# A change to a kernel

A Trainium2 kernel in raw Bass. Each change is traced through the code before it is run; then its result is given, and at the end why.

## The inputs

From the reference program:

~~~python
kernel_name = 'mk_dlrm_tower_d1_rec_r8_51d1a9'
~~~

The reference program's inputs, by name, type and shape:

~~~text
dense_ctx: float32 [512, 16]
ids: int32 [512, 8]
tbl_0: float32 [1250, 1024]
tbl_1: float32 [1250, 1024]
tbl_2: float32 [1250, 1024]
tbl_3: float32 [1250, 1024]
tbl_4: float32 [12500, 1024]
tbl_5: float32 [1250, 1024]
tbl_6: float32 [1250, 1024]
tbl_7: float32 [1250, 1024]
W_top1: float32 [1040, 512]
b_top1: float32 [512]
W_top2: float32 [512, 256]
b_top2: float32 [256]
W_top3: float32 [256, 1]
L0_rec_Wn1: float32 [1024, 1024]
L0_rec_bn1: float32 [1024]
L0_rec_Wn2: float32 [1024, 1024]
L0_rec_bn2: float32 [1024]
L0_rec_Wa1: float32 [2048, 1024]
L0_rec_ba1: float32 [1024]
L0_rec_Wa2: float32 [1024, 1024]
L0_rec_ba2: float32 [1024]
L0_rec_Wo1: float32 [2048, 1024]
L0_rec_bo1: float32 [1024]
L0_rec_Wo2: float32 [1024, 1024]
L0_rec_bo2: float32 [1024]
L0_rec_not_idx: int32 [2]
L0_rec_and_pairs: int32 [2, 2]
L0_rec_or_pairs: int32 [1, 2]
~~~

## The kernel

This version passes the check below. Parts that the changes do not touch are left out, as marked.

~~~python
from contextlib import ExitStack
import concourse.bass as bass
from concourse import mybir
ALU = mybir.AluOpType
ACT = mybir.ActivationFunctionType
AX = mybir.AxisListType
F32 = mybir.dt.float32
F32R = mybir.dt.float32r
I32 = mybir.dt.int32
P = 128
B = 512
H = 1024
KT = H // P
BT = B // P
NF = 8
# ... lines 16 to 26 stand in the diff
U_N1, U_REST, U_SLOT = 8, 16, 24
# ... lines 28 to 43 stand in the diff
        used = [base]
        def place(name, shape, dt, at=None):
            size = 4
            for n in shape[1:]:
                size *= n
            if at is None:
                at = used[0]
                used[0] += (size + 31) // 32 * 32
            return nc.alloc_sbuf_tensor_at(name, shape, dt, offset=at)
        SPLIT = 2 * KT * B * 4
        area = [used[0] + i * SPLIT for i in range(4)]
        used[0] += 4 * SPLIT
        at_a, at_b, at_c, at_d = area
        xs = [place("x0_split", [P, 2, KT, B], F32R, at_a), place("x1_split", [P, 2, KT, B], F32R, at_b)]
        us = [place("u0_split", [P, 2, KT, B], F32R, at_c), place("u1_split", [P, 2, KT, B], F32R, at_d)]
        not_out = place("not_out", [P, 2, KT, B], F32, at_a)
        slot_split = [place("slot_even", [P, 2, KT, B], F32R, at_b), place("slot_odd", [P, 2, KT, B], F32R, at_c)]
        or_split = place("or_split", [P, 2, KT, B], F32R, at_a)
        and_split = place("and_split", [P, 2, KT, B], F32R, at_b)
        z_split = place("z_split", [P, 2, KT, B], F32R, at_c)
        rows1 = place("rows_input1", [P, BT, H], F32, at_d)
        partial = place("partial", [P, KT, B], F32, at_d)
        and_sum = place("and_sum", [P, KT, B], F32, at_d + SPLIT // 2)
        h1_split = place("h1_split", [P, 2, D1 // P, B], F32R, at_d)
        h2 = place("h2", [P, D2 // P, B], F32, at_d + SPLIT // 2)
        y = place("y", [1, B], F32, at_d + SPLIT // 2 + D2 // P * B * 4)
        at_rows = used[0]
# ... lines 71 to 78 stand in the diff
        ident = place("ident", [P, P], F32)
        vec = place("vec", [P, NV], F32)
        z_bias = place("z_bias", [P, KT], F32)
        ids_sb = place("ids_sb", [P, BT, NF], I32)
        fields_i = place("fields_i", [P, NSLOT], I32)
        fields_f = place("fields_f", [P, NSLOT], F32)
        field_no = place("field_no", [P, NF], F32)
# ... lines 86 to 100 stand in the diff
        w_row = place("w_row", [P, NF], F32)
        rest_row = place("rest_row", [P, BT, NF], F32)
        rest_idx = place("rest_idx", [P, BT, NF], I32)
        w_not = place("w_not", [P, 2, NF], F32)
        w_t = place("w_t", [P, 2], F32)
        not_same = place("not_same", [P, 1], F32)
# ... lines 107 to 109 left out
        acc = [ctx.enter_context(nc.psum_tensor(f"acc{i}", [P, B], F32)) for i in range(MB)]
        tps = [ctx.enter_context(nc.psum_tensor(f"tps{i}", [P, BT, P], F32)) for i in range(TB)]
        def sem(name):
            return ctx.enter_context(nc.semaphore(name))
        ids_in = sem("ids_in")
        vec_in = sem("vec_in")
        dense_in = sem("dense_in")
        raw_in = [sem(f"raw_in{i}") for i in range(RR)]
        w_hi = sem("w_hi")
        w_lo = sem("w_lo")
# ... lines 120 to 139 stand in the diff
        or_hi = sem("or_hi")
# ... lines 141 to 151 stand in the diff
            sp.dma_start(ids_sb[:], ids.rearrange("(t p) f -> p t f", p=P)).then_inc(ids_in, 16)
            sp.dma_start(fields_i[:], fields.partition_broadcast(P)).then_inc(ids_in, 16)
            def load(chunk, c, r, first=False):
                if not first:
                    sp.wait_ge(w_lo, c - 1)
# ... lines 157 to 162 stand in the diff
                    load(i * 2 + r, i * 2 + r, r)
            with sp.Fori(16, 40) as i:
                for r in range(RR):
                    load(i * 2 + (r - 16), i * 2 + r, r)
            for c in range(80, N_CHUNK):
                load(c - 16, c, c % RR)
            sp.wait_ge(y_set, 1)
            sp.dma_start(out.rearrange("b o -> o b"), y[:]).then_inc(stored, 16)
            sp.wait_ge(stored, 16)
        @block.gpsimd
        def _(pool):
# ... lines 174 to 179 stand in the diff
                               pattern=[[-1, P]], channel_multiplier=1).then_inc(consts_set, 1)
            def gather(dst, src, idx, landed):
                pool.indirect_dma_start(dst, None, src, bass.IndirectOffsetOnAxis(ap=idx, axis=0),
                                        bounds_check=src.shape[0] - 1, oob_is_err=False).then_inc(landed, 16)
# ... lines 184 to 190 stand in the diff
            pool.wait_ge(tr_done, KT)
            for n in range(BT * NF):
                r = n % REST_RING
                if n >= REST_RING:
                    pool.wait_ge(rest_summed, n - REST_RING + 1)
                gather(rest_ring[:, r, :], table, rest_idx[:, n // NF, n % NF:n % NF + 1], rest_in[r])
# ... lines 197 to 225 stand in the diff
                for n in ns:
                    if n >= TB:
                        pe.wait_ge(tr_free[n % TB], n // TB)
                    for t in range(BT):
                        src = rows[:, n // 4, t, n % 4 * P:(n % 4 + 1) * P] if n < KT else rows1[:, t, (n - KT) * P:(n - KT + 1) * P]
                        ins = pe.transpose(tps[n % TB][:, t, :], src, ident[:])
                    ins.then_inc(tr_done, 1)
            def rest_units(t):
                pe.wait_ge(rest_summed, NF * (t + 1))
                for q in range(2):
# ... lines 236 to 244 stand in the diff
                if k == 2:
                    pe.wait_ge(rows_in[1], 64)
                    input_units(range(4, 8))
                if k == 6:
                    pe.wait_ge(rows1_in, 64)
                    input_units(range(8, 12))
                pe.wait_ge(tr_free[k % TB], k // TB + 1)
                for g in range(2):
                    if k == 0:
                        pe.wait_ge(w_lo, g + 1)
                    ins = product(g, g, xs[0], k, k, k == 0, k == KT - 1)
                    if k == KT - 1:
                        ins.then_inc(mm_done, 1)
            input_units(range(12, 16))
            for g in range(2, 16):
                f, c = g % 4 // 2, g % 8 // 4 * 2 + g % 2
                if g in REST_TR:
                    rest_units(REST_TR.index(g))
                pe.wait_ge(w_lo, g // 8 * 4 + c + 1)
                if g >= MB:
                    pe.wait_ge(acc_free[g % MB], g // MB)
                for k in range(KT):
                    if g == 2:
                        pe.wait_ge(tr_free[k % TB], (KT + k) // TB + 1)
                    ins = product(g % MB, c, xs[f], k, k, k == 0, k == KT - 1)
                ins.then_inc(mm_done, 1)
            for g in range(16):
# ... lines 272 to 302 stand in the diff
                    for part, x in enumerate((and_split, or_split)):
                        w = 2 * u + part
                        pe.wait_ge(w_lo, hh * 8 + (C_L2 + w + 1))
                        for k in range(KT):
                            if part == 0 and k == 0:
                                pe.wait_ge(and_lo, KT)
                            if part == 1 and k in (0, KT - 1):
                                pe.wait_ge(acc_free[2 + k // (KT - 1)], S_L2 // MB)
                            ins = product(u, w % 4, x, k, k, part + k == 0, part == 1 and k == KT - 1)
                    ins.then_inc(mm_done, 1)
            for j in range(D1 // P):
                pe.wait_ge(w_lo, C_T1 + j + 1)
                pe.wait_ge(acc_free[j], (S_T1 + j) // 4)
                pe.wait_ge(acc_free[2], S_T1 // MB)
                for k in range(KT - 1):
                    product(j, j, z_split, k, k, k == 0, False)
            pe.wait_ge(dense_lo, 1)
# ... lines 320 to 329 stand in the diff
                pe.wait_ge(acc_free[k], S_T2 // MB)
                if k == 0:
                    pe.wait_ge(acc_free[1], S_T2 // MB)
                for j in range(D2 // P):
                    ins = product(j, C_T2 % WR, h1_split, k, j * K2 + k, k == 0, k == K2 - 1)
                    if k == K2 - 1:
                        ins.then_inc(mm_done, 1)
            pe.wait_ge(vec_in, 16)
            pe.wait_ge(acc_free[2], (S_T3) // 4)
            for k in range(D2 // P):
                pe.wait_ge(acc_free[k], S_T2 // MB + 1)
                ins = pe.matmul(acc[2][0:1, :], vec[:, V_W3 + k:V_W3 + k + 1], h2[:, k, :], start=k == 0, stop=k == D2 // P - 1)
            ins.then_inc(mm_done, 1)
        @block.scalar
        def _(act):
            def weights_hi(r, rw, landed, steps=None):
                act.wait_ge(raw_in[rw], landed)
                if steps is not None:
                    act.wait_ge(mm_done, steps)
                act.copy(w_split[:, r, 0, :], w_raw[:, rw, :]).then_inc(w_hi, 1)
            def chunk_hi(c, steps=None):
                weights_hi(c % WR, c % RR, 16 * (c // RR + 1), steps)
            def slot_chunk_hi(s, h):
                weights_hi((h + 3) % WR, (h + 3) % RR, s * 64 + 16 * ((C_PAIR + h + 3) // RR + 1),
# ... lines 354 to 359 stand in the diff
                act.wait_ge(tr_done, n + 1)
                operand_hi(xs[n // KT], n % KT)
                if n == KT - 1:
                    chunk_hi(2)
                    chunk_hi(3)
            act.wait_ge(vec_in, 16)
            def move_rest(t):
                for q in range(2):
                    n = U_REST + 2 * t + q
                    act.wait_ge(tr_done, n + 1)
                    act.copy(z_add[:, 4 * q:4 * q + 4, t * P:(t + 1) * P], tps[n % TB][:]).then_inc(tr_free[n % TB], 1)
            for g in range(16):
# ... lines 372 to 377 left out
                act.wait_ge(mm_done, g + 1)
                bias = vec[:, V_N1 + j:V_N1 + j + 1]
                act.activation(us[f][:, 0, j, :], acc[g % MB][:], ACT.Relu, bias=bias)
                act.activation(acc[g % MB][:], acc[g % MB][:], ACT.Relu, bias=bias).then_inc(hid_hi, 1)
            for g in range(16):
                u, f, j = g % 8, g % 4 // 2, g // 4 * 2 + g % 2
                if u in SPLIT_AT:
                    c = KT + g // 8 * 4 + SPLIT_AT[u]
                    chunk_hi(c, steps_of_not_chunk(c - WR))
                if S_N2 + g in REST_TR:
                    move_rest(REST_TR.index(S_N2 + g))
                act.wait_ge(mm_done, S_N2 + g + 1)
# ... lines 390 to 403 stand in the diff
            for i in range(2):
# ... lines 405 to 412 stand in the diff
            first_operand(4, V_O1)
            act.wait_ge(mm_done, S_PAIR + 5 * KT)
            act.wait_ge(acc_free[MB - 1], (S_PAIR + 4 * KT) // MB)
            for h in range(KT):
                if h < KT - 1:
                    slot_chunk_hi(5, h)
                act.copy(and_split[:, 0, h, :], and_sum[:, h, :]).then_inc(and_hi, 1)
                act.wait_ge(pair_in, 2 * KT + h + 1)
                act.activation(or_split[:, 0, h, :], acc[h % MB][:], ACT.Relu).then_inc(or_hi, 1)
            for j in range(KT):
                for c in (C_L2 + 2 + 2 * j, C_L2 + 3 + 2 * j):
# ... lines 424 to 430 stand in the diff
                chunk_hi(c, S_T1)
            chunk_hi(C_T2, S_T1 + 1)
            for j in range(D1 // P):
                act.wait_ge(mm_done, S_T1 + j + 1)
                bias = vec[:, V_T1 + j:V_T1 + j + 1]
                act.activation(h1_split[:, 0, j, :], acc[j][:], ACT.Relu, bias=bias)
                act.activation(acc[j][:], acc[j][:], ACT.Relu, bias=bias).then_inc(h1_hi, 1)
            for j in range(D2 // P):
                act.wait_ge(mm_done, S_T2 + j + 1)
                act.activation(h2[:, j, :], acc[j][:], ACT.Relu,
                               bias=vec[:, V_T2 + j:V_T2 + j + 1]).then_inc(acc_free[j], 1)
        @block.vector
        def _(dve):
            links = [0]
            def link(ins):
                links[0] += 1
                ins.then_inc(prep, 1)
                dve.wait_ge(prep, links[0])
            def cols(ap, n, *shape):
                return ap.broadcast_to([P, *shape]) if n is None else ap
            dve.wait_ge(consts_set, 1)
            dve.wait_ge(ids_in, 32)
            dve.tensor_copy(fields_f[:], fields_i[:])
# ... lines 454 to 466 stand in the diff
                                  ALU.subtract).then_inc(w_lo, 1)
            def chunk_lo(c):
                lo_of_weights(c % WR, c % RR, c + 1)
            def slot_chunk_lo(s, h):
                lo_of_weights((h + 3) % WR, (h + 3) % RR, s * KT + (C_PAIR + h + 4))
            for c in range(2):
                chunk_lo(c)
            dve.tensor_reduce(paired[:], onehot[:, 2:NSLOT, :].rearrange("p s f -> p f s"), AX.X, ALU.max)
            link(dve.tensor_tensor(notted[:], onehot[:, 0, :], onehot[:, 1, :], ALU.max))
            link(dve.tensor_scalar(remain[:], paired[:], -1.0, 1.0, ALU.mult, ALU.add))
            link(dve.tensor_tensor(w_row[:], remain[:], notted[:], ALU.is_gt))
            link(dve.tensor_scalar(rest_row[:].rearrange("p t f -> p f t"),
                                   w_row[:].unsqueeze(2).broadcast_to([P, NF, BT]), -float(V), float(V), ALU.mult, ALU.add))
            dve.tensor_tensor(rest_idx[:], rest_row[:], row_no[:], ALU.add).then_inc(idx_set, 1)
            def operand_lo(dst, h, made):
                bank = tps[h % TB][:].rearrange("p t b -> p (t b)")
                dve.wait_ge(op_hi, made)
                dve.tensor_tensor(dst[:, 1, h, :], bank, dst[:, 0, h, :].bitcast(F32), ALU.subtract)\
                    .then_inc(tr_free[h % TB], 1)
            for n in range(2 * KT):
                operand_lo(xs[n // KT], n % KT, n + 1)
# ... lines 488 to 503 stand in the diff
            link(dve.tensor_reduce(w_t[:], w_not[:], AX.X, ALU.add))
            dve.tensor_scalar(w_t[:, 1:2], w_t[:, 1:2], not_same[:, 0:1], None, ALU.mult)
            link(dve.tensor_scalar(n_rest[:], n_rest[:], float(NPAIR), None, ALU.add))
            link(dve.reciprocal(inv_count[:], n_rest[:]))
            dve.wait_ge(vec_in, 16)
# ... lines 509 to 584 stand in the diff
                        dve.wait_ge(pair_in, KT + h + 1)
# ... lines 586 to 594 stand in the diff
                dve.wait_ge(and_hi, h + 1)
                dve.tensor_tensor(and_split[:, 1, h, :], and_sum[:, h, :], and_split[:, 0, h, :].bitcast(F32),
                                  ALU.subtract).then_inc(and_lo, 1)
                dve.wait_ge(t_added, 2 * KT)
                dve.tensor_scalar(z_add[:, h, :], z_add[:, h, :], inv_count[:, 0:1], z_bias[:, h:h + 1],
                                  ALU.mult, ALU.add).then_inc(z_fin, 1)
                add_partial(5, h)
                dve.wait_ge(or_hi, h + 1)
                dve.scalar_tensor_tensor(out=or_split[:, 1, h, :], in0=acc[h % MB][:], scalar=0.0,
                                         in1=or_split[:, 0, h, :].bitcast(F32), op0=ALU.max, op1=ALU.subtract)\
                    .then_inc(acc_free[h % MB], 1)
            for j in range(KT):
                for c in (C_L2 + 2 + 2 * j, C_L2 + 3 + 2 * j):
# ... lines 608 to 615 stand in the diff
                                         in1=z_add[:, j, :], op0=ALU.mult, op1=ALU.add).then_inc(z_in, 1)
                dve.wait_ge(z_hi, j + 1)
                dve.tensor_tensor(z_split[:, 1, j, :], acc[j % MB][:], z_split[:, 0, j, :].bitcast(F32),
                                  ALU.subtract).then_inc(acc_free[j % MB], 1)
            for c in (C_T1 + 2, C_T1 + 3, C_T2):
                chunk_lo(c)
            for j in range(D1 // P):
                dve.wait_ge(h1_hi, j + 1)
                dve.tensor_tensor(h1_split[:, 1, j, :], acc[j][:], h1_split[:, 0, j, :].bitcast(F32),
                                  ALU.subtract).then_inc(acc_free[j], 1)
            dve.wait_ge(mm_done, S_T3 + 1)
            dve.tensor_copy(y[:], acc[2][0:1, :]).then_inc(y_set, 1)
def kernel(**inputs):
    import numpy as np
    import concourse.bacc as bacc
    from concourse.bass_utils import run_bass_kernel_spmd
    def chunked(w):
        k, n = w.shape
# ... lines 634 to 655 stand in the diff
    arrays = {n: np.ascontiguousarray(v) for n, v in arrays.items()}
    args = [nc.dram_tensor(n, v.shape, mybir.dt.from_np(v.dtype), kind="ExternalInput").ap() for n, v in arrays.items()]
    out = nc.dram_tensor("out", (B, 1), F32, kind="ExternalOutput").ap()
    program(nc, *args, out, offsets)
    return run_bass_kernel_spmd(nc, [arrays], core_ids=[0]).results[0]["out"]
~~~

## The check

Each version is built for the chip and then run in the instruction-level simulator with its race detector on. The run must end, and the outputs must be finite and agree with the reference within bounds. A version can fail by a data race, a semaphore race, a deadlock, NaN or inf, wrong values, a read of memory that it has not written, or a refusal by the build. The simulator fills memory that was never written with NaN and refuses most reads of bytes that still belong to an earlier tile.

## Change 1, to the kernel above

~~~diff
--- before.py
+++ after.py
@@ -16,11 +16,17 @@
 NSLOT = 8
 NPAIR = 3
 HALF = H // 2
+NQ = 4
+QUAD = P // NQ
+QW = H // NQ
+NG = B // QUAD
+GU = NG // KT
 MB, TB = 4, 4
 WR = 4
 RR = 2
 D1, D2 = 512, 256
 KD = 16
+WARM_UP = 34
 S_N1, S_N2, S_PAIR, S_L2, S_T1, S_T2, S_T3 = 0, 16, 32, 80, 88, 92, 94
 C_PAIR, C_L2, C_T1, C_T2 = 16, 64, 80, 84
 N_CHUNK = 85
@@ -28,16 +34,21 @@
 V_N1, V_N2, V_A1, V_A2, V_O1, V_O2, V_T1, V_T2, V_W3 = 0, 8, 16, 24, 32, 40, 48, 52, 54
 NV = 56
 SPLIT_AT = {0: 3, 3: 4, 4: 5, 7: 6}
-A0_AT = (4, 5, 6, 7, 10, 11, 14, 15)
-REST_AT = (0, 3, 3, 2)
+A0_AT = (6, 7, 8, 9, 10, 11, 14, 15)
+REST_AT = (3, 0, 2, 3)
+REST_TR = (6, 10, 14, 18)
 REST_RING = 3
-REST_TR = (5, 9, 13, 17)
+REST_STEPS, _n = {}, 0
+for _g in range(2, 17):
+    REST_STEPS[_g] = range(_n, _n + REST_AT[_g % 4])
+    _n += REST_AT[_g % 4]
 def steps_of_not_chunk(c):
     layer, j = divmod(c, KT)
     return 16 * layer + j // 2 * 4 + j % 2 + 3
 def program(nc, table, ids, fields, chunks, vectors, dense, w_dense, out, offsets):
     V = table.shape[0]
     chunk_rows = chunks.rearrange("c p n -> (c p) n")
+    quarter_rows = table.rearrange("v (q c) -> (v q) c", q=NQ)
     half_rows = table.rearrange("v (g c) -> (v g) c", g=2)
     with ExitStack() as ctx:
         base = (nc.sbuf_base + 63) // 64 * 64
@@ -71,8 +82,9 @@
         rows = place("rows", [P, 2, BT, HALF], F32)
         rest_ring = place("rest_ring", [P, REST_RING, H], F32, at_rows)
         rest_acc = place("rest_acc", [P, H], F32, at_rows + REST_RING * H * 4)
+        slot_rows = place("slot_rows", [P, NG, KT, QUAD], F32, at_rows)
         dense_raw = place("dense_raw", [KD, B + D1], F32, at_rows)
-        dense_split = place("dense_split", [KD, 2, B + D1], F32R, at_rows + (B + D1) * 4)
+        dense_split = place("dense_split", [3 * QUAD, B + D1], F32R, at_rows + (B + D1) * 4)
         z_add = place("z_add", [P, KT, B], F32)
         w_raw = place("w_raw", [P, RR, KT * P], F32)
         w_split = place("w_split", [P, WR, 2, KT * P], F32R)
@@ -86,15 +98,21 @@
         offs = place("offs", [P, NF], F32)
         row_no = place("row_no", [P, BT, NF], F32)
         onehot = place("onehot", [P, NSLOT, NF], F32)
-        picked = place("picked", [P, NSLOT, BT, NF], F32)
-        slot_row = place("slot_row", [P, NSLOT, BT], F32)
+        picked = place("picked", [P, 2, BT, NF], F32)
+        in_row = place("in_row", [P, 2, BT], F32)
+        row0_idx = place("row0_idx", [P, 2, BT], I32)
         row1_idx = place("row1_idx", [P, BT], I32)
-        slot_idx = place("slot_idx", [P, NSLOT, 2, BT], I32)
+        ids_q = place("ids_q", [P, NG, NF], I32)
+        row_q = place("row_q", [P, NG, NF], F32)
+        picked_q = place("picked_q", [P, 2 * NPAIR, NG, NF], F32, at_d + SPLIT // 2)
+        slot_row = place("slot_row", [P, 2 * NPAIR, NG], F32)
+        slot_idx = place("slot_idx", [P, 2 * NPAIR, NG], I32)
+        past_end = place("past_end", [P, 1], F32)
         is_t0 = place("is_t0", [P, NSLOT], F32)
         is_t1 = place("is_t1", [P, NSLOT], F32)
-        skip = place("skip", [P, NSLOT], F32)
-        masks = place("masks", [P, NSLOT * 2], I32)
-        mask_now = place("mask_now", [P, 2], I32)
+        which_t = place("which_t", [P, NSLOT], I32)
+        w_sel = place("w_sel", [P, NSLOT], F32)
+        w_emb = place("w_emb", [P, NSLOT], F32)
         paired = place("paired", [P, NF], F32)
         notted = place("notted", [P, NF], F32)
         remain = place("remain", [P, NF], F32)
@@ -120,20 +138,21 @@
         consts_set = sem("consts_set")
         prep = sem("prep")
         idx_set = sem("idx_set")
+        quads_in = sem("quads_in")
         rows_in = [sem(f"rows_in{g}") for g in range(2)]
+        slot_in = [sem(f"slot_in{n}") for n in range(KT)]
+        tp_done = sem("tp_done")
+        selected = sem("selected")
         rows1_in = sem("rows1_in")
         rest_in = [sem(f"rest_in{r}") for r in range(REST_RING)]
         rest_summed = sem("rest_summed")
         tr_done = sem("tr_done")
         tr_free = [sem(f"tr_free{i}") for i in range(TB)]
-        picked0 = sem("picked0")
-        picked1 = sem("picked1")
         op_hi = sem("op_hi")
         mm_done = sem("mm_done")
         acc_free = [sem(f"acc_free{i}") for i in range(MB)]
         hid_hi = sem("hid_hi")
         t_added = sem("t_added")
-        mask_set = sem("mask_set")
         pair_in = sem("pair_in")
         and_hi = sem("and_hi")
         and_lo = sem("and_lo")
@@ -141,11 +160,18 @@
         z_fin = sem("z_fin")
         z_in = sem("z_in")
         z_hi = sem("z_hi")
+        dense_zero = sem("dense_zero")
         dense_hi = sem("dense_hi")
         dense_lo = sem("dense_lo")
         h1_hi = sem("h1_hi")
         y_set = sem("y_set")
         stored = sem("stored")
+        def unit_of(s, h, part):
+            if s == 0:
+                return slot_split[0][:, part, h, :], tps[h % TB][:].rearrange("p t b -> p (t b)")
+            w = GU * QUAD
+            bank = tps[h % TB][:].rearrange("p t b -> p (t b)").rearrange("p (k b) -> p k b", k=KT)
+            return slot_split[s % 2][:, part, :, h * w:(h + 1) * w], bank
         block = ctx.enter_context(nc.Block())
         @block.sync
         def _(sp):
@@ -157,6 +183,8 @@
                 sp.dma_start(w_raw[:, r, :], chunk_rows[bass.ds(chunk * P, P), :]).then_inc(raw_in[r], 16)
             load(0, 0, 0, first=True)
             load(1, 1, 1, first=True)
+            for q in range(NQ):
+                sp.dma_start(ids_q[q * QUAD:(q + 1) * QUAD], ids.rearrange("(g r) f -> r g f", r=QUAD)).then_inc(quads_in, 16)
             sp.dma_start(vec[:], vectors).then_inc(vec_in, 16)
             with sp.Fori(1, 16) as i:
                 for r in range(RR):
@@ -174,6 +202,8 @@
             for f in range(NF):
                 pool.memset(offs[:, f:f + 1], float(offsets[f]))
                 pool.memset(field_no[:, f:f + 1], float(f))
+            for q in range(NQ):
+                pool.memset(past_end[q * QUAD:(q + 1) * QUAD, :], float(NQ * (V - 1) + q))
             pool.memset(ident[:], 0.0).then_inc(consts_set, 1)
             pool.wait_ge(consts_set, 1)
             pool.affine_select(out=ident[:], in_=ident[:], compare_op=ALU.not_equal, fill=1.0, base=0,
@@ -184,7 +214,7 @@
             pool.wait_ge(idx_set, 1)
             for g in range(2):
                 for t in range(BT):
-                    gather(rows[:, g, t, :], half_rows, slot_idx[:, 0, g, t:t + 1], rows_in[g])
+                    gather(rows[:, g, t, :], half_rows, row0_idx[:, g, t:t + 1], rows_in[g])
             for t in range(BT):
                 gather(rows1[:, t, :], table, row1_idx[:, t:t + 1], rows1_in)
             pool.wait_ge(idx_set, 2)
@@ -197,29 +227,23 @@
             pool.wait_ge(idx_set, 3)
             pool.wait_ge(tr_done, U_SLOT)
             for s in range(2 * NPAIR):
-                for g in range(2):
-                    if s >= 1:
-                        pool.wait_ge(tr_done, U_SLOT + (s - 1) * KT + 4 * (g + 1))
-                    for t in range(BT):
-                        gather(rows[:, g, t, :], half_rows, slot_idx[:, 2 + s, g, t:t + 1], rows_in[g])
-            pool.wait_ge(tr_done, U_SLOT + 6 * KT)
+                for n in range(KT):
+                    if s == 1:
+                        pool.wait_ge(tp_done, KT)
+                    elif s > 1:
+                        pool.wait_ge(tp_done, (s - 1) * KT + n + 1)
+                    for g in range(GU * n, GU * (n + 1)):
+                        gather(slot_rows[:, g].rearrange("p k c -> p (k c)"), quarter_rows,
+                               slot_idx[:, s, g:g + 1], slot_in[n])
+            pool.wait_ge(tp_done, 2 * NPAIR * KT)
+            pool.memset(dense_split[:].bitcast(F32), 0.0).then_inc(dense_zero, 1)
             pool.dma_start(dense_raw[:, 0:B], dense).then_inc(dense_in, 16)
             pool.dma_start(dense_raw[:, B:B + D1], w_dense).then_inc(dense_in, 16)
         @block.tensor
         def _(pe):
-            def unit(src, bank, h):
-                for t in range(BT):
-                    c = h % 4 * P
-                    ins = pe.transpose(tps[bank][:, t, :], src[:, h // 4, t, c:c + P], ident[:])
-                ins.then_inc(tr_done, 1)
-            def slot_unit(s, h, bank):
-                if bank == 0:
-                    pe.wait_ge(rows_in[h // 4], s * 64 + 128)
-                pe.wait_ge(tr_free[bank], s * 2 + (U_SLOT + h) // 4)
-                unit(rows, bank, h)
             def product(bank, w, x, k, wk, start, stop):
                 lhs = [w_split[:, w, p, wk * P:(wk + 1) * P] for p in range(2)]
-                for n, (a, b) in enumerate(((0, 0), (1, 0), (0, 1))):
+                for n, (a, b) in enumerate(((0, 0), (0, 1), (1, 0))):
                     ins = pe.matmul(acc[bank][:], lhs[a], x[:, b, k, :], start=start and n == 0, stop=stop and n == 2)
                 return ins
             def input_units(ns):
@@ -236,9 +260,13 @@
                     n = U_REST + 2 * t + q
                     pe.wait_ge(tr_free[n % TB], n // TB)
                     for h in range(4):
-                        ins = pe.transpose(tps[n % TB][:, h, :], rest_acc[:, (4 * q + h) * P:(4 * q + h + 1) * P], ident[:])
+                        k = 4 * q + h
+                        ins = pe.transpose(tps[n % TB][:, h, :], rest_acc[:, k * P:(k + 1) * P], ident[:])
                     ins.then_inc(tr_done, 1)
             pe.wait_ge(consts_set, 2)
+            pe.wait_ge(w_hi, 1)
+            for _ in range(WARM_UP):
+                pe.transpose(tps[TB - 1][:, 0, :], ident[:], ident[:])
             pe.wait_ge(rows_in[0], 64)
             input_units(range(0, 4))
             for k in range(KT):
@@ -272,31 +300,31 @@
                 u, f, c = g % 8, g % 4 // 2, g % 8 // 4 * 2 + g % 2
                 if S_N2 + g in REST_TR:
                     rest_units(REST_TR.index(S_N2 + g))
-                if g in A0_AT:
-                    slot_unit(0, A0_AT.index(g), A0_AT.index(g) % TB)
                 pe.wait_ge(acc_free[1 + 2 * f], 4)
                 pe.wait_ge(w_lo, KT + g // 8 * 4 + c + 1)
                 pe.wait_ge(acc_free[u % MB], (S_N2 + g) // MB)
                 for k in range(KT):
                     ins = product(u % MB, c, us[f], k, k, k == 0, k == KT - 1)
                 ins.then_inc(mm_done, 1)
-            def slot_steps(s, par, build):
+            def slot_steps(s, par):
                 for h in range(KT):
-                    if build:
-                        slot_unit(s + 1, h, h % 4)
                     pe.wait_ge(w_lo, s * KT + (C_PAIR + h + 1))
-                    pe.wait_ge(acc_free[h % 4], s * 2 + (S_PAIR + h) // 4)
+                    pe.wait_ge(acc_free[h % MB], s * 2 + (S_PAIR + h) // MB)
                     for k in range(KT):
-                        if h == 0 and k in (0, 6, 7):
-                            n = U_SLOT + max(k, 5)
-                            pe.wait_ge(tr_free[n % TB], s * 2 + (n // TB + 1))
-                        ins = product(h % 4, h % 4, slot_split[par], k, k, k == 0, k == KT - 1)
+                        if h == 0 and isinstance(s, int) and s == 0:
+                            if k >= 5:
+                                pe.wait_ge(tr_free[k % TB], (U_SLOT + k) // TB + 1)
+                            elif k == 0:
+                                pe.wait_ge(tr_free[0], (U_SLOT + 4) // TB + 1)
+                        elif h == 0 and k == 0:
+                            pe.wait_ge(tr_free[TB - 1], s * 2 + ((U_SLOT + KT - 1) // TB + 1))
+                        ins = product(h % MB, h % WR, slot_split[par], k, k, k == 0, k == KT - 1)
                     ins.then_inc(mm_done, 1)
-            with pe.Fori(0, 2) as i:
-                slot_steps(i * 2, 0, True)
-                slot_steps(i * 2 + 1, 1, True)
-            slot_steps(4, 0, True)
-            slot_steps(5, 1, False)
+            slot_steps(0, 0)
+            slot_steps(1, 1)
+            with pe.Fori(1, NPAIR) as i:
+                slot_steps(i * 2, 0)
+                slot_steps(i * 2 + 1, 1)
             with pe.Fori(0, 2) as hh:
                 for u in range(4):
                     pe.wait_ge(acc_free[u], hh + S_L2 // 4)
@@ -320,10 +348,8 @@
             pe.wait_ge(acc_free[3], S_T1 // MB)
             for j in range(D1 // P):
                 product(j, j, z_split, KT - 1, KT - 1, False, False)
-                for n, (a, b) in enumerate(((0, 0), (1, 0), (0, 1))):
-                    ins = pe.matmul(acc[j][:], dense_split[:, a, B + j * P:B + (j + 1) * P], dense_split[:, b, 0:B],
-                                    start=False, stop=n == 2)
-                ins.then_inc(mm_done, 1)
+                pe.matmul(acc[j][:], dense_split[:, B + j * P:B + (j + 1) * P], dense_split[:, 0:B],
+                          start=False, stop=True).then_inc(mm_done, 1)
             K2 = D1 // P
             pe.wait_ge(w_lo, C_T2 + 1)
             for k in range(K2):
@@ -354,6 +380,10 @@
                            s * KT + (S_PAIR + h))
             def operand_hi(dst, h):
                 act.copy(dst[:, 0, h, :], tps[h % TB][:].rearrange("p t b -> p (t b)")).then_inc(op_hi, 1)
+            def slot_operand_hi(s, h):
+                act.wait_ge(selected, s * KT + h + 1)
+                dst, bank = unit_of(s, h, 0)
+                act.copy(dst, bank).then_inc(op_hi, 1)
             for c in range(2):
                 chunk_hi(c)
             for n in range(2 * KT):
@@ -390,14 +420,11 @@
                 act.activation(not_out[:, f, j, :], acc[g % MB][:], ACT.Tanh,
                                bias=vec[:, V_N2 + j:V_N2 + j + 1]).then_inc(acc_free[g % MB], 1)
                 if g in A0_AT:
-                    h = A0_AT.index(g)
-                    act.wait_ge(picked1, h + 1)
-                    operand_hi(slot_split[0], h)
+                    slot_operand_hi(0, A0_AT.index(g))
             def first_operand(s, bias_at):
                 for h in range(KT):
                     slot_chunk_hi(s, h)
-                    act.wait_ge(picked1, s * KT + (KT + h + 1))
-                    operand_hi(slot_split[1], h)
+                    slot_operand_hi(s + 1, h)
                     act.wait_ge(mm_done, s * KT + (S_PAIR + h + 1))
                     act.activation(partial[:, h, :], acc[h % MB][:], ACT.Identity,
                                    bias=vec[:, bias_at + h:bias_at + h + 1]).then_inc(acc_free[h % MB], 1)
@@ -405,8 +432,7 @@
                 first_operand(i * 2, V_A1)
                 for h in range(KT):
                     slot_chunk_hi(i * 2 + 1, h)
-                    act.wait_ge(picked1, i * (2 * KT) + (2 * KT + h + 1))
-                    operand_hi(slot_split[0], h)
+                    slot_operand_hi(i * 2 + 2, h)
                     if i == 0:
                         act.wait_ge(pair_in, h + 1)
                         act.activation(and_sum[:, h, :], acc[h % MB][:], ACT.Relu).then_inc(acc_free[h % MB], 1)
@@ -424,7 +450,10 @@
                     chunk_hi(c, S_L2 + j)
                 if j == 4:
                     act.wait_ge(dense_in, 32)
-                    act.copy(dense_split[:, 0, :], dense_raw[:]).then_inc(dense_hi, 1)
+                    act.wait_ge(dense_zero, 1)
+                    act.copy(dense_split[0:KD, :], dense_raw[:])
+                    act.copy(dense_split[QUAD:QUAD + KD, 0:B], dense_raw[:, 0:B])
+                    act.copy(dense_split[2 * QUAD:2 * QUAD + KD, B:], dense_raw[:, B:]).then_inc(dense_hi, 1)
                 act.wait_ge(z_in, j + 1)
                 act.copy(z_split[:, 0, j, :], acc[j % MB][:]).then_inc(z_hi, 1)
             for c in (C_T1 + 2, C_T1 + 3):
@@ -454,13 +483,12 @@
             link(dve.tensor_tensor(row_no[:], ids_sb[:], offs[:].unsqueeze(1).broadcast_to([P, BT, NF]), ALU.add))
             link(dve.tensor_tensor(onehot[:], fields_f[:].unsqueeze(2).broadcast_to([P, NSLOT, NF]),
                                    field_no[:].unsqueeze(1).broadcast_to([P, NSLOT, NF]), ALU.is_equal))
-            first = slice(0, 2)
-            link(dve.tensor_tensor(picked[:, first], onehot[:, first].unsqueeze(2).broadcast_to([P, 2, BT, NF]),
+            link(dve.tensor_tensor(picked[:], onehot[:, 0:2].unsqueeze(2).broadcast_to([P, 2, BT, NF]),
                                    row_no[:].unsqueeze(1).broadcast_to([P, 2, BT, NF]), ALU.mult))
-            link(dve.tensor_reduce(slot_row[:, first], picked[:, first], AX.X, ALU.add))
-            dve.tensor_scalar(slot_idx[:, 0, 0, :], slot_row[:, 0, :], 2.0, None, ALU.mult)
-            dve.tensor_scalar(slot_idx[:, 0, 1, :], slot_row[:, 0, :], 2.0, 1.0, ALU.mult, ALU.add)
-            dve.tensor_copy(row1_idx[:], slot_row[:, 1, :]).then_inc(idx_set, 1)
+            link(dve.tensor_reduce(in_row[:], picked[:], AX.X, ALU.add))
+            dve.tensor_scalar(row0_idx[:, 0, :], in_row[:, 0, :], 2.0, None, ALU.mult)
+            dve.tensor_scalar(row0_idx[:, 1, :], in_row[:, 0, :], 2.0, 1.0, ALU.mult, ALU.add)
+            dve.tensor_copy(row1_idx[:], in_row[:, 1, :]).then_inc(idx_set, 1)
             def lo_of_weights(r, rw, made):
                 dve.wait_ge(w_hi, made)
                 dve.tensor_tensor(w_split[:, r, 1, :], w_raw[:, rw, :], w_split[:, r, 0, :].bitcast(F32),
@@ -488,16 +516,20 @@
                 if n == KT - 1:
                     chunk_lo(2)
                     chunk_lo(3)
+            pairs = (P, 2 * NPAIR, NG)
+            dve.wait_ge(quads_in, 16 * NQ)
+            link(dve.tensor_tensor(row_q[:], ids_q[:], offs[:].unsqueeze(1).broadcast_to([P, NG, NF]), ALU.add))
+            link(dve.tensor_tensor(picked_q[:], onehot[:, 2:].unsqueeze(2).broadcast_to([*pairs, NF]),
+                                   row_q[:].unsqueeze(1).broadcast_to([*pairs, NF]), ALU.mult))
+            dve.tensor_reduce(slot_row[:], picked_q[:], AX.X, ALU.add)
             dve.tensor_scalar(is_t0[:], fields_f[:], fields_f[:, 0:1], None, ALU.is_equal)
             dve.tensor_scalar(is_t1[:], fields_f[:], fields_f[:, 1:2], None, ALU.is_equal)
-            link(dve.tensor_tensor(picked[:], onehot[:].unsqueeze(2).broadcast_to([P, NSLOT, BT, NF]),
-                                   row_no[:].unsqueeze(1).broadcast_to([P, NSLOT, BT, NF]), ALU.mult))
-            dve.tensor_reduce(slot_row[:], picked[:], AX.X, ALU.add)
-            link(dve.tensor_tensor(skip[:], is_t0[:], is_t1[:], ALU.max))
-            link(dve.scalar_tensor_tensor(out=slot_row[:], in0=skip[:].unsqueeze(2).broadcast_to([P, NSLOT, BT]),
-                                          scalar=float(V), in1=slot_row[:], op0=ALU.mult, op1=ALU.add))
-            dve.tensor_scalar(slot_idx[:, 2:, 0, :], slot_row[:, 2:], 2.0, None, ALU.mult)
-            dve.tensor_scalar(slot_idx[:, 2:, 1, :], slot_row[:, 2:], 2.0, 1.0, ALU.mult, ALU.add).then_inc(idx_set, 1)
+            link(dve.tensor_scalar(which_t[:], fields_f[:], fields_f[:, 1:2], None, ALU.is_equal))
+            link(dve.tensor_tensor(w_sel[:], is_t0[:], is_t1[:], ALU.max))
+            link(dve.tensor_scalar(w_emb[:], w_sel[:], -1.0, 1.0, ALU.mult, ALU.add))
+            link(dve.scalar_tensor_tensor(out=slot_row[:], in0=slot_row[:], scalar=float(1 - V),
+                                          in1=w_emb[:, 2:].unsqueeze(2).broadcast_to(pairs), op0=ALU.add, op1=ALU.mult))
+            dve.tensor_scalar(slot_idx[:], slot_row[:], float(NQ), past_end[:, 0:1], ALU.mult, ALU.add).then_inc(idx_set, 1)
             dve.tensor_reduce(n_rest[:], remain[:], AX.X, ALU.add)
             dve.tensor_scalar(not_same[:], is_t0[:, 1:2], -1.0, 1.0, ALU.mult, ALU.add)
             link(dve.tensor_tensor(w_not[:], onehot[:, 0:2, :], remain[:].unsqueeze(1).broadcast_to([P, 2, NF]), ALU.mult))
@@ -509,76 +541,97 @@
             link(dve.scalar_tensor_tensor(out=z_bias[:], in0=vec[:, V_A2:V_A2 + KT], scalar=2.0,
                                           in1=vec[:, V_O2:V_O2 + KT], op0=ALU.mult, op1=ALU.add))
             link(dve.tensor_scalar(z_bias[:], z_bias[:], inv_count[:, 0:1], None, ALU.mult))
-            dve.tensor_copy(masks[:].rearrange("p (s m) -> p s m", m=2)[:, :, 0], is_t0[:])
-            link(dve.tensor_copy(masks[:].rearrange("p (s m) -> p s m", m=2)[:, :, 1], is_t1[:]))
-            n = 0
+            rest_sum = rest_acc[:].rearrange("p (k q c) -> p q k c", q=NQ, k=KT)
+            def rest_sums(g):
+                for n in REST_STEPS.get(g, ()):
+                    t, fld = divmod(n, NF)
+                    row = rest_ring[:, n % REST_RING, :].rearrange("p (q k c) -> p q k c", q=NQ, k=KT)
+                    w = w_row[:, fld:fld + 1]
+                    dve.wait_ge(rest_in[n % REST_RING], 16 * (n // REST_RING + 1))
+                    if fld == 0:
+                        if t >= 1:
+                            dve.wait_ge(tr_done, U_REST + 2 * t)
+                        ins = dve.tensor_scalar(rest_sum, row, w, None, ALU.mult)
+                    else:
+                        dve.wait_ge(rest_summed, n)
+                        ins = dve.scalar_tensor_tensor(out=rest_sum, in0=row, scalar=w, in1=rest_sum,
+                                                       op0=ALU.mult, op1=ALU.add)
+                    ins.then_inc(rest_summed, 1)
             for g in range(16):
                 u, f, j = g % 8, g % 4 // 2, g // 4 * 2 + g % 2
                 if u in SPLIT_AT and g > 0:
                     chunk_lo(g // 8 * 4 + SPLIT_AT[u])
-                for _ in range(REST_AT[g % 4]):
-                    t, fld = divmod(n, NF)
-                    row, w = rest_ring[:, n % REST_RING, :], w_row[:, fld:fld + 1]
-                    dve.wait_ge(rest_in[n % REST_RING], 16 * (n // REST_RING + 1))
-                    if fld == 0:
-                        if t >= 1:
-                            dve.wait_ge(tr_done, U_REST + 2 * t)
-                        ins = dve.tensor_scalar(rest_acc[:], row, w, None, ALU.mult)
-                    else:
-                        dve.wait_ge(rest_summed, n)
-                        ins = dve.scalar_tensor_tensor(out=rest_acc[:], in0=row, scalar=w, in1=rest_acc[:],
-                                                       op0=ALU.mult, op1=ALU.add)
-                    ins.then_inc(rest_summed, 1)
-                    n += 1
+                rest_sums(g)
                 dve.wait_ge(hid_hi, g + 1)
                 dve.tensor_tensor(us[f][:, 1, j, :], acc[g % MB][:], us[f][:, 0, j, :].bitcast(F32), ALU.subtract)\
                     .then_inc(acc_free[g % MB], 1)
-            def pick(m, h, so_far):
-                bank = tps[h % TB][:].rearrange("p t b -> p (t b)")
-                dve.copy_predicated(bank, mask_now[:, m:m + 1].broadcast_to([P, B]), not_out[:, m, h, :])\
-                    .then_inc((picked0, picked1)[m], 1)
-                if m == 0:
-                    dve.wait_ge(picked0, so_far)
-            def set_masks(s):
-                dve.tensor_copy(mask_now[:], masks[:, 2 * s + 4:2 * s + 6]).then_inc(mask_set, 1)
-                dve.wait_ge(mask_set, s + 1)
-            set_masks(0)
+            def transpose(s, h):
+                if s == 0:
+                    if h == 0:
+                        for n in range(KT):
+                            dve.wait_ge(slot_in[n], 16 * GU)
+                    src, dst = slot_rows[:, :, h, :], tps[h % TB][:].rearrange("p t b -> p (t b)")
+                    dst = dst.rearrange("p (g r) -> p g r", g=NG)
+                else:
+                    dve.wait_ge(slot_in[h], 16 * GU * (s + 1))
+                    src = slot_rows[:, h * GU:(h + 1) * GU]
+                    dst = tps[h % TB][:].rearrange("p t b -> p (t b)").rearrange("p (k g r) -> p g k r", k=KT, g=GU)
+                dve.transpose(dst, src).then_inc(tp_done, 1)
+            def select(s, h, which):
+                dve.wait_ge(tp_done, s * KT + h + 1)
+                bank = unit_of(s, h, 0)[1]
+                blocks = not_out[:].rearrange("p m k b -> p (m k) b")
+                if s == 0:
+                    bank, result = bank.unsqueeze(1), blocks[:, bass.ds(which * KT + h, 1), :]
+                else:
+                    result = blocks[:, bass.ds(which * KT, KT), h * GU * QUAD:(h + 1) * GU * QUAD]
+                dve.scalar_tensor_tensor(out=bank, in0=result, scalar=w_sel[:, 2 + s:3 + s], in1=bank,
+                                         op0=ALU.mult, op1=ALU.add).then_inc(selected, 1)
+            def slot_operand_lo(s, h):
+                dve.wait_ge(op_hi, 2 * KT + s * KT + h + 1)
+                hi, bank = unit_of(s, h, 0)
+                dve.tensor_tensor(unit_of(s, h, 1)[0], bank, hi.bitcast(F32), ALU.subtract).then_inc(tr_free[h % TB], 1)
+            def which_result(s):
+                return dve.value_load(which_t[0:1, 2 + s:3 + s], min_val=0, max_val=1)
+            which = which_result(0)
             for g in range(16):
                 if g % 8 in SPLIT_AT:
                     chunk_lo(KT + g // 8 * 4 + SPLIT_AT[g % 8])
+                rest_sums(S_N2 + g)
                 if g in A0_AT:
                     h = A0_AT.index(g)
-                    dve.wait_ge(tr_done, U_SLOT + h + 1)
+                    if h == 0:
+                        dve.wait_ge(tr_free[TB - 1], U_SLOT // TB)
+                    transpose(0, h)
                     last = S_N2 + h // 2 * 4 + 2 + h % 2
                     dve.wait_ge(acc_free[last % MB], last // MB + 1)
-                    pick(0, h, h + 1)
-                    pick(1, h, h + 1)
-                    operand_lo(slot_split[0], h, 2 * KT + h + 1)
+                    select(0, h, which)
+                    slot_operand_lo(0, h)
             def add_not_result(f, j):
-                if j == 0:
-                    dve.wait_ge(tr_free[TB - 1], U_SLOT // TB)
-                    if f == 1:
-                        dve.wait_ge(t_added, KT)
+                if j == 0 and f == 1:
+                    dve.wait_ge(t_added, KT)
                 dve.scalar_tensor_tensor(out=z_add[:, j, :], in0=not_out[:, f, j, :], scalar=w_t[:, f:f + 1],
                                          in1=z_add[:, j, :], op0=ALU.mult, op1=ALU.add).then_inc(t_added, 1)
-            def build(s, dst, h):
-                dve.wait_ge(tr_done, s * KT + (U_SLOT + h + 1))
-                pick(0, h, s * KT + (h + 1))
-                pick(1, h, None)
+            def build(s, h, which):
+                if h == 0:
+                    transpose(s, 0)
                 slot_chunk_lo(s - 1, h)
-                operand_lo(dst, h, s * KT + (2 * KT + h + 1))
+                select(s, h, which)
+                if h < KT - 1:
+                    transpose(s, h + 1)
+                slot_operand_lo(s, h)
             def add_partial(s, h):
                 dve.wait_ge(mm_done, s * KT + (S_PAIR + h + 1))
                 dve.wait_ge(acc_free[h % MB], s * 2 + ((S_PAIR - KT + h) // MB + 1))
                 dve.tensor_tensor(acc[h % MB][:], acc[h % MB][:], partial[:, h, :], ALU.add).then_inc(pair_in, 1)
             for i in range(2):
-                set_masks(i * 2 + 1)
+                which = which_result(i * 2 + 1)
                 for h in range(KT):
-                    build(i * 2 + 1, slot_split[1], h)
+                    build(i * 2 + 1, h, which)
                     add_not_result(i, h)
-                set_masks(i * 2 + 2)
+                which = which_result(i * 2 + 2)
                 for h in range(KT):
-                    build(i * 2 + 2, slot_split[0], h)
+                    build(i * 2 + 2, h, which)
                     add_partial(i * 2 + 1, h)
                     if i == 1:
                         dve.wait_ge(acc_free[h % MB], (S_PAIR + KT + h) // MB + 1)
@@ -586,9 +639,9 @@
                         dve.scalar_tensor_tensor(out=and_sum[:, h, :], in0=acc[h % MB][:], scalar=0.0,
                                                  in1=and_sum[:, h, :], op0=ALU.max, op1=ALU.add)\
                             .then_inc(acc_free[h % MB], 1)
-            set_masks(5)
+            which = which_result(5)
             for h in range(KT):
-                build(5, slot_split[1], h)
+                build(5, h, which)
             for h in range(KT):
                 if h < KT - 1:
                     slot_chunk_lo(5, h)
@@ -608,8 +661,10 @@
                     chunk_lo(c)
                 if j == 4:
                     dve.wait_ge(dense_hi, 1)
-                    dve.tensor_tensor(dense_split[:, 1, :], dense_raw[:], dense_split[:, 0, :].bitcast(F32),
-                                      ALU.subtract).then_inc(dense_lo, 1)
+                    hi = dense_split[0:KD, :].bitcast(F32)
+                    dve.tensor_tensor(dense_split[2 * QUAD:2 * QUAD + KD, 0:B], dense_raw[:, 0:B], hi[:, 0:B], ALU.subtract)
+                    dve.tensor_tensor(dense_split[QUAD:QUAD + KD, B:], dense_raw[:, B:], hi[:, B:], ALU.subtract)\
+                        .then_inc(dense_lo, 1)
                 dve.wait_ge(z_fin, j + 1)
                 dve.wait_ge(mm_done, S_L2 + j + 1)
                 dve.scalar_tensor_tensor(out=acc[j % MB][:], in0=acc[j % MB][:], scalar=inv_count[:, 0:1],
@@ -634,22 +689,30 @@
         return w.reshape(k // P, P, n // P, P).transpose(2, 1, 0, 3).reshape(n // P, P, k)
     def columns(v):
         return v.reshape(-1, P).T
+    def embedding_order(w, axis=0):
+        shape = list(w.shape)
+        w = w.reshape(shape[:axis] + [NQ, KT, QUAD] + shape[axis + 1:]).swapaxes(axis, axis + 1)
+        return w.reshape(shape)
     a = {n: np.asarray(v) for n, v in inputs.items()}
     tables = [a[f"tbl_{f}"] for f in range(NF)]
     sizes = [t.shape[0] for t in tables]
     offsets = [sum(sizes[:f]) for f in range(NF)]
     r = {n: a["L0_rec_" + n] for n in ("Wn1", "bn1", "Wn2", "bn2", "Wa1", "ba1", "Wa2", "ba2", "Wo1", "bo1", "Wo2", "bo2")}
+    for n in ("Wn2", "Wa2", "Wo2"):
+        r[n] = embedding_order(r[n], 1)
+    for n in ("bn2", "ba2", "bo2"):
+        r[n] = embedding_order(r[n])
     second = np.stack([chunked(r["Wa2"]), chunked(r["Wo2"])], axis=1).reshape(2 * KT, P, H)
     top2 = chunked(a["W_top2"])
     chunks = np.concatenate([
         chunked(r["Wn1"]), chunked(r["Wn2"]),
-        chunked(r["Wa1"][:H]), chunked(r["Wa1"][H:]), chunked(r["Wo1"][:H]), chunked(r["Wo1"][H:]),
-        second, chunked(a["W_top1"][:H]), top2.transpose(1, 0, 2).reshape(1, P, H)])
+        *(chunked(embedding_order(w)) for w in (r["Wa1"][:H], r["Wa1"][H:], r["Wo1"][:H], r["Wo1"][H:])),
+        second, chunked(embedding_order(a["W_top1"][:H])), top2.transpose(1, 0, 2).reshape(1, P, H)])
     vectors = np.concatenate([columns(v) for v in (
         r["bn1"], r["bn2"], r["ba1"], r["ba2"], r["bo1"], r["bo2"], a["b_top1"], a["b_top2"], a["W_top3"][:, 0])], axis=1)
     fields = np.concatenate([a["L0_rec_not_idx"], a["L0_rec_and_pairs"].reshape(-1), a["L0_rec_or_pairs"].reshape(-1)])
     arrays = {
-        "table": np.concatenate(tables), "ids": a["ids"], "fields": fields, "chunks": chunks, "vectors": vectors,
+        "table": np.concatenate([*tables, np.zeros((1, H), tables[0].dtype)]), "ids": a["ids"], "fields": fields, "chunks": chunks, "vectors": vectors,
         "dense": a["dense_ctx"].T, "w_dense": a["W_top1"][H:],
     }
     nc = bacc.Bacc("TRN2", target_bir_lowering=False, num_devices=1)
~~~

### Trace

1. The hunks, in order.
 - Constants: NQ=4, QUAD=32, QW=256, NG=16, GU=2, WARM_UP, new A0_AT and REST_AT, REST_STEPS; the `quarter_rows` view.
 - SBUF: `slot_rows` at `at_rows`, `dense_split` [96, 1024], `picked_q` at `at_d + SPLIT // 2`, small index and weight tiles; masks removed.
 - Semaphores: `quads_in`, `slot_in[8]`, `tp_done`, `selected`, `dense_zero` added; `picked0/1` and `mask_set` removed. `unit_of` is new.
 - SP: four `ids_q` loads. Pool: `past_end`, quarter-row gathers, `dense_split` memset.
 - PE: warm-up transposes into `tps[3]`, no slot transposes, product order, new `slot_steps` waits, one dense matmul per j.
 - ACT: `slot_operand_hi`, three dense copies.
 - DVE: index arithmetic, `rest_sums`, 32×32 transposes into PSUM, `select` by a loaded value, dense low parts.
 - Host: `embedding_order` on weights and biases, one zero row after the tables.

2. Space. Large tiles: 131072 + 16384 (rows) + 16384 (z_add) + 8192 + 32768 = 204800 bytes. The printed small tiles, padded to 32: 512+224+32+128+4·32+128+256+256+3·32+512+512+384+384+32+8·32+32+128+128+64+32+32 = 4256. `n_rest` and `inv_count` are in omitted lines, about 64 more. The total is near 209120 against 212992 (208 KiB, the Trainium skill's SBUF page), leaving about 3.8 KB before the base. `picked_q` is 6·16·8·4 = 3072 bytes inside `at_d` and adds nothing. It fits.

3. Does `picked_q` meet live data? `rows1` takes `at_d` to +16384 and ends where `picked_q` starts. `us[1]` part 1 covers it, but only DVE writes that part, later and after `link(...)` waits. Closed.

4. Rest schedule. REST_STEPS for g=2..16 has 2,3,3,0 repeated, ending 2,3,3: 32 = BT·NF. t=0 is complete at g=4, t=1 at 8, t=2 at 12, t=3 at 16. At g=6, n=8 waits `tr_done` ≥ 18. PE produces 17 and 18 in `rest_units(0)` at its g=6, needing `rest_summed` 8 (DVE g=4) and `tr_free[0]` ≥ 4 (inputs). At g=14 DVE wants 22, PE's g=14 wants `rest_summed` 24 from g=12. The last set is summed by `rest_sums(S_N2 + 0)`, while PE asks at S_N2+2. ACT's `move_rest` uses the same REST_TR. No cycle.

5. Indices. V counts the zero row. For w_emb=1: 4(row+1−V)+4(V−1)+q = 4·row+q. For w_emb=0: 4(V−1)+q, the zero row's quarter, within bounds. `ids_q` holds b=g·32+r on each quadrant; four DMAs give 64, and DVE waits `16 * NQ`. `past_end` is written before the Pool memset that raises `consts_set`; DVE waits for 1. Could a Q7 core still be writing it? The skill says an instruction completes for all eight cores, while consecutive Pool instructions are no barrier between cores; each core takes its own share in order, so the later memset's completion covers each core's earlier share. Closed.

6. Layout. A gather puts feature q·256+k·32+c on partition q·32+r. The block transpose makes partition q·32+c, matching `reshape(NQ, KT, QUAD).swapaxes`: position k·128+q·32+c. `rest_sum` uses `(k q c)` for its destination and `(q k c)` for its source, so PE block k agrees. Wn2/Wa2/Wo2 columns and biases and Wa1/Wo1/W_top1 rows are reordered; Wn1 takes original-order inputs. For s≥1 the bank `(k g r)` viewed as g,k,r agrees with `[8, 64]` in `unit_of`.

7. Ring on `slot_rows`. At s=0 DVE waits all eight `slot_in` for 32, since block h reads every g. Pool waits `tp_done` ≥ 8 before s=1, and for s=2, n=0, 9, which is unit (1,0). At s=5, n=7: 40. Each `slot_in[n]` wait is 32(s+1), and no later gather on it is issued before the matching transpose is done. Early DMA completions cannot fill a count. The first gathers wait `tr_done` ≥ 24, the end of all `rest_acc` reads.

8. PSUM banks. DVE writes `tps[0]` first after `tr_free[3]` ≥ 6: inputs 3,7,11,15 give 4, units 19 and 23 give 6, the rest units all moved by ACT in FIFO order. `select` waits `tp_done`; ACT waits `selected`; DVE's low part waits `op_hi` = 16+s·8+h+1. DVE's early transpose of h+1 uses another bank than ACT's copy of h. A 4-byte PSUM write from VectorE is legal, and `select` and the low subtract each have one PSUM input.

9. Does `select(0, h)` read `not_out` too early? h=0 at g=6 waits step 18: `acc_free[2]` ≥ 5. h=4 at g=10 waits step 26 and h=7 at g=15 step 31; ACT increments these before its own `slot_operand_hi`. Both results' block h precede it. The removed masks' overriding rule survives: `which_t` is is_t1, the bank is zero where w_sel=1, and the index stays below 16. `which_t` is linked before any `value_load`.

10. Slot steps. At s=0, k=0 waits `tr_free[0]` ≥ 8 (unit 4), then k=5,6,7 wait 8 on their banks. For s≥1 every product needs all columns, and `tr_free[3]` ≥ 2s+8 is unit 7 (s=1: 10, s=5: 18). Might ACT overwrite operand s−1 when building s+1? `slot_chunk_hi(s, h)` first waits `mm_done` ≥ 8s+32+h, so all steps of s−1 are done. DVE's low writes follow `op_hi`. Building (s,7) needs only step (s−1,6) through its weight chunk, so PE is not waited on in a circle. `pe.Fori(1, NPAIR)` gives s=2..5.

11. Lost waits. `add_not_result` dropped `tr_free[TB-1]`; the same DVE wait now stands before `transpose(0, 0)`. PE's slot units went with their `tr_done` waits; the highest remaining is 24. Chunk 15's split at DVE g=8 waits ACT's split, which needs `mm_done` 24. The `selected` waits at ACT g=6,7 do not depend on it.

12. Dense. Rows 0:16 hold hi·hi, 32:48 x hi with w lo, 64:80 x lo with w hi. The rest is zeroed by the Pool memset after `tp_done` 48, with `dense_zero` before ACT's copies. All 96 rows are written before `dense_lo`. Each engine's inputs start in quadrant 0. Question: is an F32 memset of an F32R operand accepted? Zero needs no rounding, but the Trainium skill does not say how a builder treats it. This stays open as a small build risk, together with the three-free-dimension forms of `dve.transpose` and `scalar_tensor_tensor`.

13. Warm-up. 34 transposes write `tps[3]` after `consts_set` ≥ 2; unit 3 overwrites on the same in-order engine, and ACT reads only after `tr_done` 4. Product order changes only the sum order, with `start` still on n=0.

14. Weighing. No race, cycle or layout error was found. The riskiest new access is ACT's column-wise write of `slot_split[(s+1)%2]`, closed by the `mm_done` wait of `slot_chunk_hi`. The residual doubt is a refusal by the build over operand forms. The forecast is a pass.

Verdict before the run: it passes the check (chance of passing: 77 in 100).

### Result

The version was refused by the build.

~~~text
AssertionError: scalar_tensor_tensor: in1 lowers to [[1024, 128], [32, 4], [128, 8], [1, 32]], which has 3 free dimensions of more than one element; the compiler back end takes at most two besides the partition dimension (contiguous dimensions merge: slice or rearrange the operand so that they do, or issue one scalar_tensor_tensor per outer index) (the compiler back end: "ScalarTensorTensor instruction requires 2D or 3D inputs")
  line 722, in kernel: program(nc, *args, out, offsets)
  line 471, in program: @block.vector
  line 564, in _: rest_sums(g)
  line 557, in rest_sums: ins = dve.scalar_tensor_tensor(out=rest_sum, in0=row, scalar=w, in1=rest_sum,
~~~

## Trying a fix

Step 12 left this open. `rest_sum` reads `rest_acc` as q, k, c: the message's [32, 4], [128, 8], [1, 32], three unmergeable free dimensions where two are allowed. `rest_sums` passes it as `out` and `in1`. One instruction per q leaves two; other printed `scalar_tensor_tensor` operands have at most two.

~~~diff
--- before.py
+++ after.py
@@ -555,6 +555,7 @@
                     else:
                         dve.wait_ge(rest_summed, n)
-                        ins = dve.scalar_tensor_tensor(out=rest_sum, in0=row, scalar=w, in1=rest_sum,
-                                                       op0=ALU.mult, op1=ALU.add)
+                        for q in range(NQ):
+                            ins = dve.scalar_tensor_tensor(out=rest_sum[:, q], in0=row[:, q], scalar=w, in1=rest_sum[:, q],
+                                                           op0=ALU.mult, op1=ALU.add)
                     ins.then_inc(rest_summed, 1)
             for g in range(16):
~~~

Each piece is [128, 8], [1, 32] per partition. The four pieces touch disjoint columns, and only the last raises `rest_summed`, so every count stays as it was; earlier passing code likewise lets the last Vector instruction signal for its predecessors. No space is added. The main remaining risk is a second refusal that this one hid, most likely over the three free dimensions of `dve.transpose` for s of 1 and more. Chance of passing: 70 in 100.

The patched version failed with a data race.

~~~text
RaceCondition: Serialization hazard (Pool instruction with Q7 core 2 writing SBUF partitions 32-47 then Pool instruction with Q7 core 0 writing SBUF partitions 32-47): the earlier instruction is Pool instruction #20 and engine Pool is only synchronized with Pool instructions through #4 when the current instruction issues; two Q7 cores both reading, or both writing, the same 16 SBUF partitions at the same time can corrupt data and hang the Pool engine (seen on trn2 hardware). Make the Pool engine wait for the earlier instruction's completion before it issues the current one.
Earlier instruction:
I-212 :  PL Memset out=[dt.float32@field_no_80_set+7:[[8, 128], [1, 1]]] mode=Const constant=1088421888 
Current instruction:
I-214 :  PL Memset out=[dt.float32@past_end_93_set+32:[[1, 32], [1, 1]]] mode=Const constant=1202062464 
~~~

### A second try, on top of the first

The first fault is gone: the build passed, and a race that it hid now shows. The earlier instruction is the last `field_no` memset (constant 1088421888 is 7.0), all 128 partitions, core 2 writing 32-47. The current one is the `past_end` memset for q=1: it starts at partition 32, so core 0 writes 32-47. No wait stands between them. Step 5 assumed that a core keeps its partitions; cores are counted from the operand's start. The slices for q=2 and 3 have the same slip. A repair needs waits before each of these, or an engine without such cores. `past_end` is read by the Vector engine alone, so that engine can set it, leaving every `consts_set` count alone. The other printed Pool compute operands start at partition 0, `dense_split` included.

~~~diff
--- before.py
+++ after.py
@@ -203,6 +203,4 @@
                 pool.memset(offs[:, f:f + 1], float(offsets[f]))
                 pool.memset(field_no[:, f:f + 1], float(f))
-            for q in range(NQ):
-                pool.memset(past_end[q * QUAD:(q + 1) * QUAD, :], float(NQ * (V - 1) + q))
             pool.memset(ident[:], 0.0).then_inc(consts_set, 1)
             pool.wait_ge(consts_set, 1)
@@ -518,4 +516,6 @@
                     chunk_lo(3)
             pairs = (P, 2 * NPAIR, NG)
+            for q in range(NQ):
+                dve.memset(past_end[q * QUAD:(q + 1) * QUAD, :], float(NQ * (V - 1) + q))
             dve.wait_ge(quads_in, 16 * NQ)
             link(dve.tensor_tensor(row_q[:], ids_q[:], offs[:].unsqueeze(1).broadcast_to([P, NG, NF]), ALU.add))
~~~

No Pool compute operand then starts off partition 0, so each core keeps its own partitions. The four Vector memsets precede several `link` waits, which cover them before `past_end` is read for `slot_idx`. The values and the space stay the same. What remains is whatever the early stop hid: the loaded `which` index, the Vector transposes into PSUM and the ring waits have not yet run in the simulator. Chance of passing: 77 in 100.

The patched version passed the check.

The pass confirms both patches together and cures both faults. Each rest step of fields 1 to 7 becomes four instructions, and `past_end` moves from Pool to Vector; nothing else is given up. The patched version was not run on a chip. "A repair needs waits before each of these" is false: on Pool, one wait before the q=1 slice would cover q=2 and 3, but the `ident` memset after them would need another.

## Why change 1 failed

Two rules decide the case. By the build's message, `scalar_tensor_tensor` takes at most two free dimensions of more than one element, counted after contiguous ones merge. Before the change, `rest_acc[:]` and its ring row were each one contiguous run.

The second fault lay behind the refusal. In a Pool compute instruction the Q7 cores are counted from the operand's start partition. Two cores that both read, or both write, the same 16 partitions need a completion wait or an explicit drain between their instructions. Before the change, every printed Pool compute operand started at partition 0, so each core kept its partitions.

On a chip. The build refuses this version, so no program exists and nothing reaches a chip.

The trace in hindsight. Step 12 comes nearest to the refusal. It leaves open "the three-free-dimension forms of `dve.transpose` and `scalar_tensor_tensor`" but names no operand, and step 14 keeps it as "residual doubt". Step 6 followed the `rest_sum` layout without lowering it to steps and counts. The limit itself is a rule of the build that had to be known. The passing run shows that the `dve.transpose` forms are accepted.

Step 5 asked whether a Q7 core could still be writing `past_end`, and answered for the later reader on Vector. It did not compare one Pool memset with the next. "Each core takes its own share in order" does not keep two cores off the same partitions once the slices start at partitions 32, 64 and 96. Step 14's "No race" is therefore false, and so is the closing claim of a pass.

The rest schedule of step 4 and the `slot_rows` waits of step 7 hold.

To carry over. When a change feeds a permuted `rearrange` view to `scalar_tensor_tensor`, write out step and count per free dimension, merge the contiguous ones, and see that at most two of more than one element remain for each operand. When a Pool compute operand starts off partition 0, count the Q7 cores from that start, and compare the partitions that each core reads and writes with those of the Pool instructions before and after it that no completion wait or explicit drain separates from it.
